# CSP block with Winograd convolutions and self-attention bottlenecks

A Trainium2 kernel in Tile, and a series of changes to it. Each change is traced through the code, then its result is given.

The input holds B = 8 images of 512 channels and 32 by 32 pixels, and the kernel runs `cv1`, N = 2 attention bottlenecks and `cv2` on each, with C = 256 and NM = 2 channel chunks. TensorE does every product into PSUM; ScalarE applies batch norm, `Tanh` and `Exp`; VectorE finishes SiLU as `(tanh(h) + 1) * h` with h half of the batch norm output, so `sh` and `bh` carry a factor 0.5. The 3x3 convolutions are Winograd products whose transforms leave a factor 48, which the 1/48 on the `bn_m1` columns of `sh` removes. `attention_fast` takes `Exp` without a maximum and stores all row sums in `sums_all`; at the end a range test on them decides whether a loop with `attention_general` recomputes everything. Tiles of one tag share `bufs` slots, semaphores are generated from the accesses, and `tc.issue_after` adds order on one engine's queue.

## The inputs

The reference program's inputs, by name, type and shape:

~~~text
x: float32 [8, 512, 32, 32]
L0_conv_cv1_w: float32 [512, 512, 1, 1]
L0_conv_cv1_bn: float32 [4, 512]
L0_conv_cv2_w: float32 [512, 1024, 1, 1]
L0_conv_cv2_bn: float32 [4, 512]
L0_conv_m_cv1_w: float32 [2, 256, 256, 3, 3]
L0_conv_m_cv1_bn: float32 [2, 4, 256]
L0_conv_m_qkv_w: float32 [2, 768, 256, 1, 1]
L0_conv_m_rw: float32 [2, 1, 4, 64, 1, 32]
L0_conv_m_rh: float32 [2, 1, 4, 64, 32, 1]
L0_conv_m_cv2_w: float32 [2, 256, 256, 1, 1]
L0_conv_m_cv2_bn: float32 [2, 4, 256]
~~~

## The kernel

This version passes the check below.

~~~python
from contextlib import ExitStack
from types import SimpleNamespace
import concourse.bass as bass
import concourse.tile as tile
from concourse import mybir
from concourse._compat import with_exitstack
from concourse.bass import ts
from concourse.masks import make_identity
F32 = mybir.dt.float32
I32 = mybir.dt.int32
AF = mybir.ActivationFunctionType
ALU = mybir.AluOpType
AX = mybir.AxisListType
PSUM = bass.MemoryType.PSUM
PE = mybir.EngineType.PE
P = 128
BN_EPS = 1e-3
GN_EPS = 1e-5
GROUP = 16
HD = 64
SUM_MAX, SUM_MIN = 1e18, 1e-18
@with_exitstack
def kernel_body(
    ctx: ExitStack,
    tc: tile.TileContext,
    x: bass.AP,
    cv1_w: bass.AP,
    cv1_bn: bass.AP,
    cv2_w: bass.AP,
    cv2_bn: bass.AP,
    m_cv1_w: bass.AP,
    m_cv1_bn: bass.AP,
    m_qkv_w: bass.AP,
    m_rw: bass.AP,
    m_rh: bass.AP,
    m_cv2_w: bass.AP,
    m_cv2_bn: bass.AP,
    out: bass.AP,
):
    nc = tc.nc
    B, C1, HW = x.shape
    C2 = out.shape[1]
    N, C = m_cv1_w.shape[:2]
    F = m_rw.shape[2]
    NX = C1 // P
    NM = C // P
    NO = C2 // P
    NJ = HW // P
    HALF = 512
    NH = HW // HALF
    ROWS = HALF // F
    SCALE = HD**-0.5
    NT, NW = F // 4, F // 2
    PAIRS = 3
    NC = 4
    const = ctx.enter_context(tc.tile_pool(name="const", bufs=1))
    fast = ctx.enter_context(ExitStack())
    act = fast.enter_context(tc.tile_pool(name="act", bufs=1))
    def load_x(pool, b, c, bufs):
        xt = pool.tile([P, HW], F32, tag="x", name="x", bufs=bufs)
        src = x[b, ts(c, P), :] if isinstance(b, int) else x[bass.ds(b, 1), ts(c, P), :][0]
        nc.sync.dma_start(xt, src)
        return xt
    xs = [load_x(act, 0, c, NX) for c in range(NX)]
    def ring(shape, name):
        return const.tile(shape, F32, tag="u", name=name, bufs=5)
    def load_w1():
        w = ring([P, NX, 2 * C], "w1")
        nc.sync.dma_start(w, cv1_w.rearrange("(k p) o -> p k o", p=P))
        return w
    def load_w2():
        nk = (2 + N) * NM // 2
        ws = [ring([P, nk, C2], f"w2_{i}") for i in range(2)]
        for i, w in enumerate(ws):
            nc.sync.dma_start(w, cv2_w[ts(i, nk * P), :].rearrange("(k p) o -> p k o", p=P))
        return ws
    w1 = load_w1()
    bn_chunks = []
    def bn_slot(src, n):
        at = len(bn_chunks)
        for c in range(n):
            bn_chunks.append(src[ts(c, P), :])
        return at
    bn_cv1 = bn_slot(cv1_bn, NX)
    bn_m1 = [bn_slot(m_cv1_bn[n], NM) for n in range(N)]
    bn_m2 = [bn_slot(m_cv2_bn[n], NM) for n in range(N)]
    bn_cv2 = bn_slot(cv2_bn, NO)
    NBN = len(bn_chunks)
    bnp = const.tile([P, NBN, 4], F32, name="bnp")
    for i, src in enumerate(bn_chunks):
        nc.gpsimd.dma_start(bnp[:, i, :], src)
    qkv_sb = const.tile([P, N, NM, 3 * C], F32, name="qkv_sb")
    m2_sb = const.tile([P, N, NM, C], F32, name="m2_sb")
    rw_sb = const.tile([P, N, NM, F], F32, name="rw_sb")
    rh_sb = const.tile([P, N, NM, F], F32, name="rh_sb")
    def load_bottleneck(n):
        nc.sync.dma_start(qkv_sb[:, n], m_qkv_w[n].rearrange("(k p) o -> p k o", p=P))
        nc.sync.dma_start(rw_sb[:, n], m_rw[n].rearrange("(k p) f -> p k f", p=P))
        nc.sync.dma_start(rh_sb[:, n], m_rh[n].rearrange("(k p) f -> p k f", p=P))
        nc.sync.dma_start(m2_sb[:, n], m_cv2_w[n].rearrange("(k p) o -> p k o", p=P))
    ident = const.tile([P, P], F32, name="ident")
    make_identity(nc, ident)
    ones = const.tile([P, HD], F32, name="ones")
    nc.gpsimd.memset(ones, 1.0)
    gmat = const.tile([P, P // GROUP, GROUP], F32, name="gmat")
    nc.gpsimd.memset(gmat, 1.0 / GROUP)
    nc.gpsimd.affine_select(
        out=gmat, in_=gmat, compare_op=ALU.is_ge, fill=0.0, base=0,
        pattern=[[-GROUP, P // GROUP], [0, GROUP]], channel_multiplier=1,
    )
    nc.gpsimd.affine_select(
        out=gmat, in_=gmat, compare_op=ALU.is_ge, fill=0.0, base=GROUP - 1,
        pattern=[[GROUP, P // GROUP], [0, GROUP]], channel_multiplier=-1,
    )
    gmat = gmat.rearrange("p g c -> p (g c)")
    mhalf = const.tile([P, max(NBN, NX)], F32, name="mhalf")
    nc.gpsimd.memset(mhalf, -0.5)
    ypad = []
    for n in range(N + 1):
        yp = const.tile([P, NM, F + 2, F], F32, name=f"ypad{n}")
        for c in range(NM):
            nc.gpsimd.memset(yp[:, c, 0, :], 0.0)
            nc.gpsimd.memset(yp[:, c, F + 1, :], 0.0)
        ypad.append(yp)
    sh = const.tile([P, NBN], F32, name="sh")
    bh = const.tile([P, NBN], F32, name="bh")
    rstd = const.tile([P, NBN], F32, name="rstd")
    nc.vector.tensor_scalar(rstd, bnp[:, :, 3], BN_EPS, None, ALU.add)
    nc.gpsimd.tensor_tensor(rstd, rstd, mhalf[:, :NBN], ALU.pow)
    nc.vector.scalar_tensor_tensor(sh, bnp[:, :, 0], 0.5, rstd, ALU.mult, ALU.mult)
    nc.vector.tensor_tensor(bh, bnp[:, :, 2], sh, ALU.mult)
    nc.vector.scalar_tensor_tensor(bh, bnp[:, :, 1], 0.5, bh, ALU.mult, ALU.subtract)
    for at in bn_m1:
        nc.vector.tensor_scalar(sh[:, at : at + NM], sh[:, at : at + NM], 1 / 48, None, ALU.mult)
    u_dram = [
        [[tc.dram_tile([P, NM, 2, NC, P], F32, name=f"u{n}{oc}{i}") for i in range(PAIRS)] for oc in range(NM)]
        for n in range(N)
    ]
    def new_u(name):
        return ring([P, NM, 2, NC, P], name)
    def make_u(n, oc, k, us, tag, raw_tag, bufs=(1, 1)):
        raw = act.tile([P, 9, P], F32, tag=raw_tag, name="raw", bufs=bufs[1])
        nc.sync.dma_start(raw, m_cv1_w[n, ts(k, P), :, ts(oc, P)])
        g0, g1, g2 = (raw[:, 3 * r : 3 * r + 3, :] for r in range(3))
        tmp = act.tile([P, 5, 3, P], F32, tag=tag, name="u_tmp", bufs=bufs[0])
        both, other, rows = tmp[:, 0], tmp[:, 1], tmp[:, 2:4]
        stt, tt = nc.vector.scalar_tensor_tensor, nc.vector.tensor_tensor
        for i in range(PAIRS):
            if i == 0:
                nc.scalar.mul(other, g1, -4.0)
                tt(both, g0, g2, ALU.add)
                stt(rows[:, 0], both, -4.0, other, ALU.mult, ALU.add)
                stt(rows[:, 1], both, -4.0, other, ALU.mult, ALU.subtract)
            elif i == 1:
                stt(both, g2, 4.0, g0, ALU.mult, ALU.add)
                stt(rows[:, 0], g1, 2.0, both, ALU.mult, ALU.add)
                stt(rows[:, 1], g1, -2.0, both, ALU.mult, ALU.add)
            else:
                nc.scalar.mul(rows[:, 0], g0, 6.0)
                nc.scalar.mul(rows[:, 1], g2, 24.0)
            u = us[i][:, k]
            c0, c1, c2 = (rows[:, :, c, :] for c in range(3))
            ends = tmp[:, 4, 0:2, :]
            tt(ends, c0, c2, ALU.add)
            tt(u[:, :, 1, :], ends, c1, ALU.add)
            tt(u[:, :, 2, :], ends, c1, ALU.subtract)
            nc.scalar.mul(u[:, :, 0, :], c0, 2.0)
            nc.scalar.mul(u[:, :, 3, :], c2, 2.0)
            if k == NM - 1:
                nc.gpsimd.dma_start(u_dram[n][oc][i], us[i])
    def load_u(n, oc, i):
        u = new_u("u")
        nc.sync.dma_start(u, u_dram[n][oc][i])
        return u
    NSUM = B * N * NM * NH
    QP = 2 * HALF // P
    sums_all = const.tile([P, NSUM, QP], F32, name="sums_all")
    def img(ap):
        return ap.rearrange("p (h w) -> p h w", w=F)
    def inner(yp, c, half):
        return yp[:, c, 1 + half * ROWS : 1 + (half + 1) * ROWS, :].rearrange("p h w -> p (h w)")
    def stages(act, small, ps_big, ps_av, n_pt):
        def silu_parts(ps, k):
            h = act.tile([P, HALF], F32, tag="h", name="h", bufs=2)
            t = act.tile([P, HALF], F32, tag="t", name="t", bufs=2)
            nc.scalar.activation(h, ps, AF.Identity, scale=sh[:, k : k + 1], bias=bh[:, k : k + 1])
            nc.scalar.activation(t, h, AF.Tanh)
            return h, t
        def silu(dst, ps, k):
            h, t = silu_parts(ps, k)
            nc.vector.scalar_tensor_tensor(dst, t, 1.0, h, ALU.add, ALU.mult)
        def conv1x1(w_of, rhs_of, nk, ks=None, ps=None):
            if ps is None:
                ps = ps_big.tile([P, NH, HALF], F32, tag="big", name="ps")
            for k in range(nk) if ks is None else ks:
                for half in range(NH):
                    nc.tensor.matmul(
                        ps[:, half, :], w_of(k), rhs_of(k, half), start=(k == 0), stop=(k == nk - 1)
                    )
            return ps
        def tiles_in(yp):
            stt, tt = nc.vector.scalar_tensor_tensor, nc.vector.tensor_tensor
            vs, ecs = [], []
            for i in range(PAIRS):
                v_all = act.tile([P, NM, 2, NC, NT * NW], F32, tag="pt", name="v_in", bufs=n_pt)
                for k in range(NM):
                    y = yp[:, k]
                    def rows(a, n=1, step=1):
                        return bass.AP(
                            tensor=y.tensor, offset=y[:, a : a + 1, :].offset,
                            ap=[y.ap[0], [4 * F, NT], [step * F, n], [1, F]],
                        )
                    def flat(ap):
                        return ap.rearrange("p t a w -> p t (a w)")
                    def tmp(tag):
                        return act.tile([P, NT, 2, F], F32, tag=tag, name="w_tmp", bufs=2)
                    e = act.tile([P, 2, NT, F + 2], F32, tag="acc", name="w_rows", bufs=2)
                    nc.gpsimd.memset(e[:, :, :, 0:1], 0.0)
                    nc.gpsimd.memset(e[:, :, :, F + 1 : F + 2], 0.0)
                    to = [e[:, r, :, 1 : F + 1] for r in range(2)]
                    if i == 0:
                        ba = tmp("rs")
                        stt(flat(ba), flat(rows(1, 2)), -4.0, flat(rows(3, 2)), ALU.mult, ALU.add)
                        tt(to[0], ba[:, :, 1], ba[:, :, 0], ALU.add)
                        tt(to[1], ba[:, :, 1], ba[:, :, 0], ALU.subtract)
                    elif i == 1:
                        ec = tmp("wt")
                        ecs.append(ec)
                        tt(flat(ec), flat(rows(3, 2)), flat(rows(1, 2)), ALU.subtract)
                        stt(to[0], ec[:, :, 0], 2.0, ec[:, :, 1], ALU.mult, ALU.add)
                        stt(to[1], ec[:, :, 0], -2.0, ec[:, :, 1], ALU.mult, ALU.add)
                    else:
                        ec, g = ecs[k], tmp("rs")
                        tt(g, rows(0, 2, 5), rows(2, 2), ALU.subtract)
                        stt(to[0], g[:, :, 0], 4.0, ec[:, :, 1], ALU.mult, ALU.add)
                        stt(to[1], ec[:, :, 0], -4.0, g[:, :, 1], ALU.mult, ALU.add)
                    v = v_all[:, k].rearrange("p r c (t j) -> p r t j c", j=NW)
                    def pairs_of(a):
                        return e[:, :, :, a : a + F].rearrange("p r t (j b) -> p r t j b", b=2)
                    mid = pairs_of(1)
                    tt(v[..., 1], mid[..., 0], mid[..., 1], ALU.add)
                    tt(v[..., 2], mid[..., 1], mid[..., 0], ALU.subtract)
                    tt(v[..., 0::3], pairs_of(0), pairs_of(2), ALU.subtract)
                vs.append(v_all)
            return vs
        def columns_out(r, ps):
            m2 = act.tile([P, 2, NT * NW], F32, tag="h", name="m2", bufs=2)
            nc.scalar.copy(m2, ps[:, :, 2, :])
            nc.vector.tensor_tensor(r[..., 0], ps[:, :, 1, :], m2, ALU.add)
            nc.vector.tensor_tensor(r[..., 1], ps[:, :, 1, :], m2, ALU.subtract)
            nc.vector.tensor_tensor(r[..., 0], ps[:, :, 0, :], r[..., 0], ALU.add)
            nc.vector.scalar_tensor_tensor(r[..., 1], ps[:, :, 3, :], -1.0, r[..., 1], ALU.mult, ALU.add)
        def rows_out(dst, r12, r34, ends):
            sd = act.tile([P, 2, 2, NT * F], F32, tag="acc", name="sd", bufs=2)
            s_, d_, big_s, big_d = sd[:, 0, 0], sd[:, 0, 1], sd[:, 1, 0], sd[:, 1, 1]
            stt, tt = nc.vector.scalar_tensor_tensor, nc.vector.tensor_tensor
            def tiles(ap):
                return ap.rearrange("p (t w) -> p t w", w=F)
            def to(r):
                return dst.rearrange("p (t r w) -> p r t w", r=4, w=F)[:, r]
            def first():
                for i, rr in enumerate((r12, r34)):
                    tt(sd[:, i, 0], rr[:, 0], rr[:, 1], ALU.add)
                    tt(sd[:, i, 1], rr[:, 0], rr[:, 1], ALU.subtract)
                stt(to(1), tiles(big_d), 2.0, tiles(d_), ALU.mult, ALU.add)
                stt(to(2), tiles(big_s), 4.0, tiles(s_), ALU.mult, ALU.add)
            def last():
                tt(ends, ends, sd[:, 0], ALU.add)
                tt(to(0), tiles(ends[:, 0]), tiles(big_s), ALU.add)
                stt(to(3), tiles(big_d), 8.0, tiles(ends[:, 1]), ALU.mult, ALU.add)
            return first, last
        def gn_stats(mv, c, xt):
            st = small.tile([P, NH, 6], F32, tag="st", name="st")
            for half in range(NH):
                nc.vector.bn_stats(st[:, half, :], xt[:, ts(half, HALF)])
            nc.vector.bn_aggr(mv[:, c, :], st.rearrange("p a b -> p (a b)"))
        def gn_mean(mv):
            ps = ps_big.tile([P, NX], F32, tag="big", name="gm_ps")
            nc.tensor.matmul(ps, gmat, mv[:, :, 0], start=True, stop=True)
            gm = small.tile([P, NX], F32, tag="gm", name="gm")
            dev = small.tile([P, NX], F32, tag="dev", name="dev")
            nc.vector.tensor_copy(gm, ps)
            nc.vector.tensor_tensor(dev, mv[:, :, 0], gm, ALU.subtract)
            nc.vector.tensor_tensor(dev, dev, dev, ALU.mult)
            nc.vector.tensor_tensor(dev, dev, mv[:, :, 1], ALU.add)
            return gm, dev
        def gn_rstd(dev):
            ps = ps_big.tile([P, NX], F32, tag="big", name="gv_ps")
            nc.tensor.matmul(ps, gmat, dev, start=True, stop=True)
            gr = small.tile([P, NX], F32, tag="gr", name="gr")
            nc.vector.tensor_scalar(gr, ps, GN_EPS, None, ALU.add)
            nc.gpsimd.tensor_tensor(gr, gr, mhalf[:, :NX], ALU.pow)
            return gr
        def group_norm(xts):
            mv = small.tile([P, NX, 2], F32, tag="mv", name="mv", bufs=2)
            def stats(cs):
                for c in cs:
                    gn_stats(mv, c, xts[c])
            def apply(cs, gm, gr):
                for c in cs:
                    last = nc.vector.tensor_scalar(
                        xts[c], xts[c], gm[:, c : c + 1], gr[:, c : c + 1], ALU.subtract, ALU.mult
                    )
                return last
            stats(range(NX // 2))
            yield
            stats(range(NX // 2, NX))
            gm, dev = gn_mean(mv)
            yield
            gr = gn_rstd(dev)
            apply(range(NX // 2), gm, gr)
            yield
            yield apply(range(NX // 2, NX), gm, gr)
        def project(n, z):
            q = act.tile([P, NM, HW], F32, tag="q", name="q")
            kr = act.tile([P, NM, HW], F32, tag="k", name="kr")
            vT = act.tile([P, NJ, C], F32, tag="v", name="vT")
            def qk(c):
                for which in (1, 0):
                    o = which * C + c * P
                    ps = conv1x1(
                        lambda k: qkv_sb[:, n, k, o : o + P], lambda k, half: z[:, k, ts(half, HALF)], NM
                    )
                    for half in range(NH):
                        if which == 0:
                            nc.scalar.copy(q[:, c, ts(half, HALF)], ps[:, half, :])
                            continue
                        dst = img(kr[:, c, ts(half, HALF)])
                        rw = rw_sb[:, n, c, :].unsqueeze(1).to_broadcast([P, ROWS, F])
                        rh = rh_sb[:, n, c, ts(half, ROWS)].unsqueeze(2).to_broadcast([P, ROWS, F])
                        nc.vector.tensor_tensor(dst, img(ps[:, half, :]), rw, ALU.add)
                        nc.vector.tensor_tensor(dst, dst, rh, ALU.add)
            qk(0)
            per = NH * HALF // C
            for j0 in range(0, NJ, per):
                ps = ps_big.tile([P, per, C], F32, tag="big", name="v_ps")
                for j in range(per):
                    for k in range(NM):
                        nc.tensor.matmul(
                            ps[:, j, :], z[:, k, ts(j0 + j, P)], qkv_sb[:, n, k, 2 * C : 3 * C],
                            start=(k == 0), stop=(k == NM - 1),
                        )
                for g in range(0, per, per // NH):
                    nc.scalar.copy(vT[:, j0 + g : j0 + g + per // NH, :], ps[:, g : g + per // NH, :])
            for c in range(1, NM):
                qk(c)
            return q, kr, vT
        def attention_fast(n, z, at, behind):
            q, kr, vT = project(n, z)
            ao = act.tile([P, NM, HW], F32, tag="z", name="ao")
            groups = [(c, half) for c in range(NM) for half in range(NH)]
            steps = [(g, j) for g in range(len(groups)) for j in range(NJ)]
            PAIR = 2
            pairs = [steps[i : i + PAIR] for i in range(0, len(steps), PAIR)]
            pts, accs, avs = {}, {}, {}
            def logits(pair):
                g, j0 = pair[0]
                c, half = groups[g]
                pt = act.tile([P, PAIR, 2, HALF], F32, tag="pt", name="pt", bufs=n_pt)
                pts[pair[0]] = pt
                for i, (_, j) in enumerate(pair):
                    ps = ps_big.tile([P, 2, HALF], F32, tag="big", name="l_ps")
                    for hd in range(2):
                        r = slice(hd * HD, (hd + 1) * HD)
                        for kh in range(2):
                            o = j * P + kh * HD
                            nc.tensor.matmul(
                                ps[kh * HD : (kh + 1) * HD, hd, :], kr[r, c, o : o + HD],
                                q[r, c, ts(half, HALF)], start=True, stop=True,
                            )
                    nc.scalar.activation(pt[:, i], ps, AF.Exp, scale=SCALE)
                if j0 == 0:
                    accs[g] = act.tile([P, 2, HALF], F32, tag="acc", name="acc", bufs=2)
                    return nc.vector.tensor_tensor(accs[g], pt[:, 0], pt[:, 1], ALU.add)
                for i in range(PAIR):
                    ins = nc.vector.tensor_tensor(accs[g], accs[g], pt[:, i], ALU.add)
                return ins
            def times_v(pair):
                g, j0 = pair[0]
                c, half = groups[g]
                pt = pts.pop(pair[0])
                if j0 == 0:
                    avs[g] = ps_av.tile([P, 2, HALF], F32, tag="av", name="av_ps")
                for i, (_, j) in enumerate(pair):
                    for kh in range(2):
                        r = slice(kh * HD, (kh + 1) * HD)
                        for hd in range(2):
                            o = c * P + hd * HD
                            nc.tensor.matmul(
                                avs[g][hd * HD : (hd + 1) * HD, kh, :], vT[r, j, o : o + HD],
                                pt[r, i, hd, :], start=(j == 0), stop=(j == NJ - 1),
                            )
                if j0 + PAIR == NJ:
                    av = avs.pop(g)
                    dst = ao[:, c, ts(half, HALF)]
                    nc.scalar.copy(dst, av[:, 0])
                    nc.vector.tensor_tensor(dst, av[:, 1], dst, ALU.add)
            def sums(g):
                ps = ps_big.tile([P, 2, HALF], F32, tag="big", name="s_ps")
                acc = accs.pop(g)
                for kh in range(2):
                    r = slice(kh * HD, (kh + 1) * HD)
                    for hd in range(2):
                        nc.tensor.matmul(
                            ps[hd * HD : (hd + 1) * HD, kh, :], ones[r], acc[r, hd, :],
                            start=True, stop=True,
                        )
                s_dram = tc.dram_tile([2, 2, HALF], F32, name=f"s_dram{at + g}")
                rows = [act.tile([P, HALF], F32, tag=t, name="s_row", bufs=2) for t in ("h", "t")]
                for kh, row in enumerate(rows):
                    nc.scalar.copy(row, ps[:, kh, :])
                    for hd in range(2):
                        nc.sync.dma_start(s_dram[kh, hd : hd + 1, :], row[hd * HD : hd * HD + 1, :])
                return ps, rows, s_dram
            def total(g, s_dram):
                cs = small.tile([P, 2, QP], F32, tag="cs", name="cs", bufs=2)
                nc.sync.dma_start(cs, s_dram.rearrange("k h (i r) -> (h i) k r", r=QP))
                nc.vector.tensor_tensor(sums_all[:, at + g, :], cs[:, 0], cs[:, 1], ALU.add)
                return sums_all[:, at + g, :]
            def spread(g, s_dram):
                rs = act.tile([P, HALF], F32, tag="rs", name="rs", bufs=2)
                rc = small.tile([P, QP], F32, tag="rc", name="rc", bufs=2)
                nc.vector.reciprocal(rc, total(g, s_dram))
                r_dram = tc.dram_tile([2, HALF], F32, name=f"r_dram{at + g}")
                nc.sync.dma_start(r_dram.rearrange("h (i r) -> (h i) r", r=QP), rc)
                for hd in range(2):
                    nc.sync.dma_start(
                        rs[hd * HD : (hd + 1) * HD, :], r_dram[hd : hd + 1, :].to_broadcast([HD, HALF])
                    )
                return rs
            def scale(g, rs):
                c, half = groups[g]
                dst = ao[:, c, ts(half, HALF)]
                nc.vector.tensor_tensor(dst, dst, rs, ALU.mult)
            NQ = NJ // PAIR
            s_drams, rss = {}, {}
            for i in range(len(pairs) + 1):
                if i < len(pairs):
                    added = logits(pairs[i])
                    g, at_q = divmod(i, NQ)
                    with tc.issue_after(added.ins):
                        if at_q == NQ - 2 and g > 0:
                            rss[g - 1] = spread(g - 1, s_drams[g - 1])
                        if at_q == 0 and g > 1:
                            scale(g - 2, rss.pop(g - 2))
                if i > 0:
                    times_v(pairs[i - 1])
                    g, j0 = pairs[i - 1][0]
                    if j0 == 0:
                        if g > 0:
                            s_drams[g - 1] = sums(g - 1)[2]
                        with tc.issue_after(added.ins):
                            behind.get(g, lambda: None)()
            with tc.issue_after(added.ins):
                behind.get(len(groups), lambda: None)()
            g = len(groups) - 1
            ps, rows, s_dram = sums(g)
            with tc.issue_after(added.ins):
                behind.get(len(groups) + 1, lambda: None)()
            scale(g - 1, rss.pop(g - 1))
            rs = act.tile([P, HALF], F32, tag="rs", name="rs", bufs=2)
            nc.vector.tensor_tensor(rs, ps[:, 1, :], rows[0], ALU.add)
            nc.vector.reciprocal(rs, rs)
            scale(g, rs)
            return ao, lambda: total(g, s_dram)
        def attention_general(n, z):
            IB = 256
            NIB = HW // IB
            NIC = IB // P
            q, kr, vT = project(n, z)
            ao = act.tile([P, NM, HW], F32, tag="z", name="ao")
            for c in range(NM):
                for ib in range(NIB):
                    sums = small.tile([P, NIC, 2], F32, tag="sums", name="sums")
                    pts = [act.tile([P, NJ, IB], F32, tag="pt", name="gpt", bufs=n_pt) for _ in range(2)]
                    for ic in range(NIC):
                        i0 = ib * IB + ic * P
                        for hd in range(2):
                            r = slice(hd * HD, (hd + 1) * HD)
                            ps = ps_big.tile([P, NH, HALF], F32, tag="big", name="l_ps")
                            for half in range(NH):
                                nc.tensor.matmul(
                                    ps[:, half, :], q[r, c, i0 : i0 + P], kr[r, c, ts(half, HALF)],
                                    start=True, stop=True,
                                )
                            nm = small.tile([P, 1], F32, tag="nm", name="nm")
                            flat = ps.rearrange("p a b -> p (a b)")
                            nc.vector.tensor_reduce(nm, flat, AX.X, ALU.max, negate=True)
                            nc.vector.tensor_scalar(nm, nm, SCALE, None, ALU.mult)
                            e = act.tile([P, HW], F32, tag="e", name="e", bufs=1)
                            nc.scalar.activation(
                                e, flat, AF.Exp, bias=nm, scale=SCALE, accum_out=sums[:, ic, hd : hd + 1]
                            )
                            for g in range(0, NJ, 4):
                                tp = ps_av.tile([P, 4, P], F32, tag="av", name="tp")
                                for j in range(4):
                                    nc.tensor.transpose(tp[:, j, :], e[:, ts(g + j, P)], ident)
                                nc.vector.tensor_copy(pts[hd][:, g : g + 4, ts(ic, P)], tp)
                    ri = small.tile([P, NIC, 2], F32, tag="ri", name="ri")
                    nc.vector.reciprocal(ri, sums)
                    rb = small.tile([P, NIC, 2, HD], F32, tag="rb", name="rb", bufs=2)
                    nc.gpsimd.tensor_copy(rb, ri.unsqueeze(3).to_broadcast([P, NIC, 2, HD]))
                    ps = ps_av.tile([P, 2, IB], F32, tag="av", name="av_ps")
                    for ic in range(NIC):
                        nc.tensor.matmul(
                            ps[:, 1, ts(ic, P)], rb[:, ic].rearrange("p a b -> p (a b)"), ident,
                            start=True, stop=True,
                        )
                    for hd in range(2):
                        for j in range(NJ):
                            o = c * P + hd * HD
                            nc.tensor.matmul(
                                ps[hd * HD : (hd + 1) * HD, 0, :], vT[:, j, o : o + HD], pts[hd][:, j, :],
                                start=(j == 0), stop=(j == NJ - 1),
                            )
                    rs = small.tile([P, IB], F32, tag="rs", name="rs", bufs=2)
                    nc.scalar.copy(rs, ps[:, 1, :])
                    nc.vector.tensor_tensor(ao[:, c, ts(ib, IB)], ps[:, 0, :], rs, ALU.mult)
            return ao
        def cv1(w, xts, y0, y1, ocs):
            for oc in ocs:
                ps = conv1x1(lambda k: w[:, k, ts(oc, P)], lambda k, half: xts[k][:, ts(half, HALF)], NX)
                for half in range(NH):
                    dst = y0[:, oc, ts(half, HALF)] if oc < NM else inner(y1, oc - NM, half)
                    silu(dst, ps[:, half, :], bn_cv1 + oc)
        def conv3x3(n, vs, u_of):
            z = act.tile([P, NM, HW], F32, tag="z", name="z")
            for oc in range(NM):
                us = u_of(oc)
                r = act.tile([P, 2, 2, NT * NW, 2], F32, tag="acc", name="r_mid", bufs=2)
                ends = act.tile([P, 2, NT * NW, 2], F32, tag="rs", name="r_ends", bufs=2)
                rs = (r[:, 0], r[:, 1], ends)
                flat = [a.rearrange("p r q o -> p r (q o)") for a in rs]
                first, last = rows_out(z[:, oc, :], *flat)
                for i in range(PAIRS):
                    ps = ps_big.tile([P, 2, NC, NT * NW], F32, tag="big", name="c3_ps")
                    for row in range(2):
                        for col in range(NC):
                            for k in range(NM):
                                nc.tensor.matmul(
                                    ps[:, row, col, :], us[i][:, k, row, col, :], vs[i][:, k, row, col, :],
                                    start=(k == 0), stop=(k == NM - 1),
                                )
                    columns_out(rs[i], ps)
                    if i == 1:
                        first()
                last()
                for half in range(NH):
                    part = z[:, oc, ts(half, HALF)]
                    silu(part, part, bn_m1[n] + oc)
            return z
        def m2(n, ao, yi, dst_of):
            pss = [ps_big.tile([P, NH, HALF], F32, tag="big", name="m2_ps") for _ in range(NM)]
            for half in range(NH):
                for oc in range(NM):
                    for k in range(NM):
                        nc.tensor.matmul(
                            pss[oc][:, half, :], m2_sb[:, n, k, ts(oc, P)], ao[:, k, ts(half, HALF)],
                            start=(k == 0), stop=(k == NM - 1),
                        )
            for half in range(NH):
                for oc in range(NM):
                    h, t = silu_parts(pss[oc][:, half, :], bn_m2[n] + oc)
                    nc.vector.scalar_tensor_tensor(t, t, 1.0, h, ALU.add, ALU.mult)
                    last = nc.vector.tensor_tensor(dst_of(oc, half), t, inner(yi, oc, half), ALU.add)
            return last
        def cv2_products(w2, ys, oc, ks, ps=None):
            def cat(k, half):
                part, c = divmod(k, NM)
                if part in (1, 2):
                    return inner(ys[part], c, half)
                return ys[part][:, c, ts(half, HALF)]
            nk = (2 + N) * NM
            return conv1x1(lambda k: w2[2 * k // nk][:, k % (nk // 2), ts(oc, P)], cat, nk, ks, ps)
        def cv2(b, w2, ys, begun=None):
            def rows_of(dram, oc, half):
                if isinstance(b, int):
                    return dram[b, ts(oc, P), ts(half, HALF)]
                return dram[bass.ds(b, 1), ts(oc, P), ts(half, HALF)][0]
            def residual(oc, half):
                t = act.tile([P, HALF], F32, tag="xr", name="x_res", bufs=2)
                nc.gpsimd.dma_start(t, rows_of(x, oc, half))
                return t
            pieces = [(oc, half) for oc in range(NO) for half in range(NH)]
            res = [residual(*pieces[0]), residual(*pieces[1])]
            for i, (oc, half) in enumerate(pieces):
                if half == 0:
                    ks = range((2 + N) * NM)
                    if i == 0 and begun is not None:
                        ps = cv2_products(w2, ys, oc, ks[-NM:], begun)
                    else:
                        ps = cv2_products(w2, ys, oc, ks)
                h, t = silu_parts(ps[:, half, :], bn_cv2 + oc)
                nc.vector.scalar_tensor_tensor(t, t, 1.0, h, ALU.add, ALU.mult)
                nc.vector.tensor_tensor(t, t, res.pop(0), ALU.add)
                q = nc.sync if isinstance(b, int) and i + 2 >= len(pieces) and b == B - 1 else nc.gpsimd
                q.dma_start(rows_of(out, oc, half), t)
                if i + 2 < len(pieces):
                    res.append(residual(*pieces[i + 2]))
        return SimpleNamespace(**locals())
    small = fast.enter_context(tc.tile_pool(name="small", bufs=4))
    ps_big = fast.enter_context(tc.tile_pool(name="ps_big", bufs=3, space=PSUM))
    ps_av = fast.enter_context(tc.tile_pool(name="ps_av", bufs=1, space=PSUM))
    s = stages(act, small, ps_big, ps_av, 3)
    def new_y0():
        return act.tile([P, NM, HW], F32, tag="y0", name="y0", bufs=2)
    Y0S, Y1S = range(NM), range(NM, 2 * NM)
    us = {}
    def make_all(n, oc):
        for i in range(PAIRS):
            us[oc, i] = new_u("u_new")
        for k in range(NM):
            make_u(n, oc, k, [us[oc, i] for i in range(PAIRS)], "q", "kv"[k])
    with tc.issue_after([*s.group_norm(xs)][-1].ins):
        make_all(0, 0)
    y0 = new_y0()
    s.cv1(w1, xs, y0, ypad[0], [*Y1S, *Y0S])
    vs = s.tiles_in(ypad[0])
    load_bottleneck(0)
    nxt = None
    for b in range(B):
        more = b + 1 < B
        y1, y1n, y2 = ypad[b % 2], ypad[(b + 1) % 2], ypad[N]
        def u_of(n):
            def of(oc):
                if b == 0 and (oc, 0) not in us:
                    make_all(n, oc)
                return [us.pop((oc, i)) if (oc, i) in us else load_u(n, oc, i) for i in range(PAIRS)]
            return of
        z = s.conv3x3(0, vs, u_of(0))
        if b == 0:
            load_bottleneck(1)
        if more:
            xs = [load_x(act, b + 1, c, NX) for c in range(NX)]
        norm = s.group_norm(xs) if more else iter(())
        groups = iter(range(NM * NH))
        def ahead():
            nonlocal w1
            g = next(groups)
            next(norm, None)
            if g == 0:
                if more:
                    w1 = load_w1()
                for at in ((0, 0), (0, 1), (0, 2), (1, 0)):
                    if b > 0:
                        us[at] = load_u(1, *at)
                    elif at[0] == 0:
                        us[at] = new_u("u_new")
            if b == 0 and g < NM:
                make_u(1, 0, g, [us[0, i] for i in range(PAIRS)], "y0", "pt", (2, 3))
        def first():
            nonlocal nxt
            if more:
                nxt = new_y0()
                s.cv1(w1, xs, nxt, y1n, Y1S[: NM // 2])
        def second():
            if more:
                s.cv1(w1, xs, nxt, y1n, Y1S[NM // 2 :])
        NG = NM * NH
        ao, check = s.attention_fast(0, z, b * N * NM * NH, {**{g: ahead for g in range(NG)}, NG: first, NG + 1: second})
        last = s.m2(0, ao, y1, lambda oc, half: inner(y2, oc, half))
        if more:
            s.cv1(w1, xs, nxt, y1n, Y0S)
        vs = s.tiles_in(y2)
        with tc.issue_after(last.ins):
            check()
        z = s.conv3x3(1, vs, u_of(1))
        w2 = begun = None
        def ahead():
            nonlocal w2
            w2 = load_w2()
            if more:
                for i in range(PAIRS):
                    us[0, i] = load_u(0, 0, i)
        def first():
            nonlocal begun
            begun = s.cv2_products(w2, (y0, y1, y2), 0, range(N * NM))
        def second():
            s.cv2_products(w2, (y0, y1, y2), 0, range(N * NM, (1 + N) * NM), begun)
        ao, check = s.attention_fast(1, z, (b * N + 1) * NM * NH, {1: ahead, NG: first, NG + 1: second})
        ylast = act.tile([P, NM, HW], F32, tag="v", name="ylast")
        last = s.m2(1, ao, y2, lambda oc, half: ylast[:, oc, ts(half, HALF)])
        with tc.issue_after(last.ins):
            check()
            if more:
                vs = s.tiles_in(y1n)
        s.cv2(b, w2, (y0, y1, y2, ylast), begun)
        y0 = nxt
    ends = const.tile([P, 2], F32, name="ends")
    flat_sums = sums_all.rearrange("p a b -> p (a b)")
    nc.vector.tensor_reduce(ends[:, 0:1], flat_sums, AX.X, ALU.max)
    nc.vector.tensor_reduce(ends[:, 1:2], flat_sums, AX.X, ALU.min)
    good = const.tile([P, 1], F32, name="good")
    nc.vector.tensor_scalar(ends[:, 0:1], ends[:, 0:1], SUM_MAX, None, ALU.is_lt)
    nc.vector.tensor_scalar(ends[:, 1:2], ends[:, 1:2], SUM_MIN, None, ALU.is_gt)
    nc.vector.tensor_tensor(good, ends[:, 0:1], ends[:, 1:2], ALU.mult)
    g_ps = ps_av.tile([1, 1], F32, tag="av", name="g_ps")
    nc.tensor.matmul(g_ps, good, ones[:, 0:1], start=True, stop=True)
    n_good = const.tile([1, 1], I32, name="n_good")
    nc.vector.tensor_copy(n_good, g_ps)
    fast.close()
    held = nc.values_load(n_good[0:1, 0:1])
    with tc.If(held < P):
        with ExitStack() as gs:
            g_act = gs.enter_context(tc.tile_pool(name="g_act", bufs=1))
            g_small = gs.enter_context(tc.tile_pool(name="g_small", bufs=4))
            g_big = gs.enter_context(tc.tile_pool(name="g_big", bufs=2, space=PSUM))
            g_av = gs.enter_context(tc.tile_pool(name="g_av", bufs=2, space=PSUM))
            g = stages(g_act, g_small, g_big, g_av, 3)
            with tc.For_i(0, B, 1) as b:
                xts = [load_x(g_act, b, c, NX) for c in range(NX)]
                for _ in g.group_norm(xts):
                    pass
                g_y0 = g_act.tile([P, NM, HW], F32, tag="y0", name="y0")
                g.cv1(load_w1(), xts, g_y0, ypad[0], range(2 * NM))
                yi = ypad[0]
                for n in range(N):
                    z = g.conv3x3(n, g.tiles_in(yi), lambda oc: [load_u(n, oc, i) for i in range(PAIRS)])
                    ao = g.attention_general(n, z)
                    if n + 1 < N:
                        g.m2(n, ao, yi, lambda oc, half: inner(ypad[N], oc, half))
                        yi = ypad[N]
                g_last = g_act.tile([P, NM, HW], F32, tag="v", name="ylast")
                g.m2(N - 1, ao, yi, lambda oc, half: g_last[:, oc, ts(half, HALF)])
                g.cv2(b, load_w2(), (g_y0, ypad[0], ypad[N], g_last))
_ORDER = [
    "x", "cv1_w", "cv1_bn", "cv2_w", "cv2_bn", "m_cv1_w", "m_cv1_bn", "m_qkv_w", "m_rw", "m_rh",
    "m_cv2_w", "m_cv2_bn",
]
def _laid_out(inputs):
    import numpy as np
    a = {k.removeprefix("L0_conv_"): np.asarray(v) for k, v in inputs.items()}
    b, c1, f, _ = a["x"].shape
    n, c = a["m_cv1_w"].shape[:2]
    a["x"] = a["x"].reshape(b, c1, f * f)
    for k in ("cv1_w", "cv2_w"):
        a[k] = a[k][:, :, 0, 0].T
    for k in ("m_qkv_w", "m_cv2_w"):
        a[k] = a[k][:, :, :, 0, 0].transpose(0, 2, 1)
    a["m_cv1_w"] = a["m_cv1_w"].transpose(0, 2, 3, 4, 1).reshape(n, c, 9, c)
    for k in ("cv1_bn", "cv2_bn"):
        a[k] = a[k].T
    for k in ("m_cv1_bn", "m_cv2_bn"):
        a[k] = a[k].transpose(0, 2, 1)
    for k in ("m_rw", "m_rh"):
        a[k] = a[k].reshape(n, c, f)
    return {k: np.ascontiguousarray(a[k]) for k in _ORDER}
def kernel(**inputs):
    import concourse.bacc as bacc
    from concourse.bass_utils import run_bass_kernel_spmd
    shape = tuple(inputs["x"].shape)
    laid = _laid_out(inputs)
    nc = bacc.Bacc("TRN2", target_bir_lowering=False, num_devices=1)
    arrays, args = {}, []
    for name in _ORDER:
        a = laid[name]
        arrays[f"in_{name}_dram"] = a
        args.append(
            nc.dram_tensor(f"in_{name}_dram", a.shape, mybir.dt.from_np(a.dtype), kind="ExternalInput").ap()
        )
    flat = (shape[0], shape[1], shape[2] * shape[3])
    args.append(nc.dram_tensor("out_0_dram", flat, F32, kind="ExternalOutput").ap())
    with tile.TileContext(nc) as tc:
        kernel_body(tc, *args)
    r = run_bass_kernel_spmd(nc, [arrays], core_ids=[0])
    return r.results[0]["out_0_dram"].reshape(shape)
~~~

## The check

Each version is built for the chip and then run in the instruction-level simulator with its race detector on. The run must end, and the outputs must be finite and agree with the reference within bounds. A version can fail by a data race (a PSUM bank conflict among them), a semaphore race, a deadlock, NaN or inf, wrong values, a read of memory that it has not written, or a refusal by the build. The simulator fills memory that was never written with NaN and refuses most reads of bytes that still belong to an earlier tile. Tile gives a tile its slot at its first write; tiles of one tag take their slots in the order in which the code first writes them, while other ready work may be reordered; a deadlock over slots is found when the kernel is built.

## Change 1, to the kernel above

~~~diff
--- before.py
+++ after.py
@@ -122,14 +122,16 @@
             nc.gpsimd.memset(yp[:, c, 0, :], 0.0)
             nc.gpsimd.memset(yp[:, c, F + 1, :], 0.0)
         ypad.append(yp)
+    spare = const.tile([P, 1], F32, name="spare")
+    nc.gpsimd.memset(spare, 0.0)
     sh = const.tile([P, NBN], F32, name="sh")
     bh = const.tile([P, NBN], F32, name="bh")
     rstd = const.tile([P, NBN], F32, name="rstd")
     nc.vector.tensor_scalar(rstd, bnp[:, :, 3], BN_EPS, None, ALU.add)
     nc.gpsimd.tensor_tensor(rstd, rstd, mhalf[:, :NBN], ALU.pow)
-    nc.vector.scalar_tensor_tensor(sh, bnp[:, :, 0], 0.5, rstd, ALU.mult, ALU.mult)
+    nc.vector.tensor_tensor(sh, bnp[:, :, 0], rstd, ALU.mult)
     nc.vector.tensor_tensor(bh, bnp[:, :, 2], sh, ALU.mult)
-    nc.vector.scalar_tensor_tensor(bh, bnp[:, :, 1], 0.5, bh, ALU.mult, ALU.subtract)
+    nc.vector.tensor_tensor(bh, bnp[:, :, 1], bh, ALU.subtract)
     for at in bn_m1:
         nc.vector.tensor_scalar(sh[:, at : at + NM], sh[:, at : at + NM], 1 / 48, None, ALU.mult)
     u_dram = [
@@ -180,15 +182,10 @@
     def inner(yp, c, half):
         return yp[:, c, 1 + half * ROWS : 1 + (half + 1) * ROWS, :].rearrange("p h w -> p (h w)")
     def stages(act, small, ps_big, ps_av, n_pt):
-        def silu_parts(ps, k):
-            h = act.tile([P, HALF], F32, tag="h", name="h", bufs=2)
-            t = act.tile([P, HALF], F32, tag="t", name="t", bufs=2)
-            nc.scalar.activation(h, ps, AF.Identity, scale=sh[:, k : k + 1], bias=bh[:, k : k + 1])
-            nc.scalar.activation(t, h, AF.Tanh)
-            return h, t
-        def silu(dst, ps, k):
-            h, t = silu_parts(ps, k)
-            nc.vector.scalar_tensor_tensor(dst, t, 1.0, h, ALU.add, ALU.mult)
+        def silu(dst, src, k):
+            return nc.scalar.activation(dst, src, AF.Silu, scale=sh[:, k : k + 1], bias=bh[:, k : k + 1])
+        def table_of(func):
+            nc.scalar.activation(spare, spare, func)
         def conv1x1(w_of, rhs_of, nk, ks=None, ps=None):
             if ps is None:
                 ps = ps_big.tile([P, NH, HALF], F32, tag="big", name="ps")
@@ -368,7 +365,10 @@
                                 ps[kh * HD : (kh + 1) * HD, hd, :], kr[r, c, o : o + HD],
                                 q[r, c, ts(half, HALF)], start=True, stop=True,
                             )
-                    nc.scalar.activation(pt[:, i], ps, AF.Exp, scale=SCALE)
+                    exp = nc.scalar.activation(pt[:, i], ps, AF.Exp, scale=SCALE)
+                if pair is pairs[-1]:
+                    with tc.issue_after(exp.ins):
+                        table_of(AF.Silu)
                 if j0 == 0:
                     accs[g] = act.tile([P, 2, HALF], F32, tag="acc", name="acc", bufs=2)
                     return nc.vector.tensor_tensor(accs[g], pt[:, 0], pt[:, 1], ALU.add)
@@ -547,7 +547,9 @@
                 last()
                 for half in range(NH):
                     part = z[:, oc, ts(half, HALF)]
-                    silu(part, part, bn_m1[n] + oc)
+                    last_silu = silu(part, part, bn_m1[n] + oc)
+            with tc.issue_after(last_silu.ins):
+                table_of(AF.Exp)
             return z
         def m2(n, ao, yi, dst_of):
             pss = [ps_big.tile([P, NH, HALF], F32, tag="big", name="m2_ps") for _ in range(NM)]
@@ -560,8 +562,8 @@
                         )
             for half in range(NH):
                 for oc in range(NM):
-                    h, t = silu_parts(pss[oc][:, half, :], bn_m2[n] + oc)
-                    nc.vector.scalar_tensor_tensor(t, t, 1.0, h, ALU.add, ALU.mult)
+                    t = act.tile([P, HALF], F32, tag="t", name="t", bufs=2)
+                    silu(t, pss[oc][:, half, :], bn_m2[n] + oc)
                     last = nc.vector.tensor_tensor(dst_of(oc, half), t, inner(yi, oc, half), ALU.add)
             return last
         def cv2_products(w2, ys, oc, ks, ps=None):
@@ -590,8 +592,8 @@
                         ps = cv2_products(w2, ys, oc, ks[-NM:], begun)
                     else:
                         ps = cv2_products(w2, ys, oc, ks)
-                h, t = silu_parts(ps[:, half, :], bn_cv2 + oc)
-                nc.vector.scalar_tensor_tensor(t, t, 1.0, h, ALU.add, ALU.mult)
+                t = act.tile([P, HALF], F32, tag="t", name="t", bufs=2)
+                silu(t, ps[:, half, :], bn_cv2 + oc)
                 nc.vector.tensor_tensor(t, t, res.pop(0), ALU.add)
                 q = nc.sync if isinstance(b, int) and i + 2 >= len(pieces) and b == B - 1 else nc.gpsimd
                 q.dma_start(rows_of(out, oc, half), t)
~~~

The change replaces the `Identity`/`Tanh` pair with one `AF.Silu`, drops the 0.5 from `sh` and `bh`, and adds `table_of` calls that apply `AF.Exp` or `AF.Silu` to `spare` in place. Two things are to be checked: whether every reader of `sh` and `bh` wants the unhalved affine, and whether the value in `spare` stays finite over all the `table_of` calls.

`sh` becomes gamma times `rstd`, and `bh` becomes `bnp[:, :, 1]` minus mean times `sh`: the whole batch norm. The 1/48 on the `bn_m1` columns cancels the factor that `make_u` leaves in `z`, 24 over rows and 2 over columns. The readers are the `silu` calls of `cv1`, `conv3x3`, `m2` and `cv2`, each now one `AF.Silu` on that affine. The first place holds.

`spare` starts at 0, and each `table_of` reads what the previous one wrote. `conv3x3` ends with `table_of(AF.Exp)` and the last pair of `attention_fast` with `table_of(AF.Silu)`, so the two alternate, two of each per image. The Exp values run 1, exp(0.731) = 2.08, exp(1.85) = 6.33 and exp(6.32) = 557, and Silu returns 557 unchanged in effect.

The fifth Exp, in the first `conv3x3` of the third image, takes exp(557). fp32 ends near exp(88.7), so `spare` becomes inf in all its rows. `table_of` is the only reader of `spare`, so a chip's `out` would not be harmed; the simulator's demand for finite values is broken.

Verdict: it produces NaN or inf.

Result: the version produced NaN or inf.

~~~text
NonfiniteError: dt.float32@spare_120_set:[[1, 128], [1, 1]]_acted has 128 nonfinite elements, 100%
~~~

## Change 2, to the kernel above

~~~diff
--- before.py
+++ after.py
@@ -122,14 +122,16 @@
             nc.gpsimd.memset(yp[:, c, 0, :], 0.0)
             nc.gpsimd.memset(yp[:, c, F + 1, :], 0.0)
         ypad.append(yp)
+    spare = const.tile([P, 1], F32, name="spare")
+    nc.gpsimd.memset(spare, 0.0)
     sh = const.tile([P, NBN], F32, name="sh")
     bh = const.tile([P, NBN], F32, name="bh")
     rstd = const.tile([P, NBN], F32, name="rstd")
     nc.vector.tensor_scalar(rstd, bnp[:, :, 3], BN_EPS, None, ALU.add)
     nc.gpsimd.tensor_tensor(rstd, rstd, mhalf[:, :NBN], ALU.pow)
-    nc.vector.scalar_tensor_tensor(sh, bnp[:, :, 0], 0.5, rstd, ALU.mult, ALU.mult)
+    nc.vector.tensor_tensor(sh, bnp[:, :, 0], rstd, ALU.mult)
     nc.vector.tensor_tensor(bh, bnp[:, :, 2], sh, ALU.mult)
-    nc.vector.scalar_tensor_tensor(bh, bnp[:, :, 1], 0.5, bh, ALU.mult, ALU.subtract)
+    nc.vector.tensor_tensor(bh, bnp[:, :, 1], bh, ALU.subtract)
     for at in bn_m1:
         nc.vector.tensor_scalar(sh[:, at : at + NM], sh[:, at : at + NM], 1 / 48, None, ALU.mult)
     u_dram = [
@@ -180,15 +182,10 @@
     def inner(yp, c, half):
         return yp[:, c, 1 + half * ROWS : 1 + (half + 1) * ROWS, :].rearrange("p h w -> p (h w)")
     def stages(act, small, ps_big, ps_av, n_pt):
-        def silu_parts(ps, k):
-            h = act.tile([P, HALF], F32, tag="h", name="h", bufs=2)
-            t = act.tile([P, HALF], F32, tag="t", name="t", bufs=2)
-            nc.scalar.activation(h, ps, AF.Identity, scale=sh[:, k : k + 1], bias=bh[:, k : k + 1])
-            nc.scalar.activation(t, h, AF.Tanh)
-            return h, t
-        def silu(dst, ps, k):
-            h, t = silu_parts(ps, k)
-            nc.vector.scalar_tensor_tensor(dst, t, 1.0, h, ALU.add, ALU.mult)
+        def silu(dst, src, k):
+            return nc.scalar.activation(dst, src, AF.Silu, scale=sh[:, k : k + 1], bias=bh[:, k : k + 1])
+        def table_of(func):
+            nc.scalar.activation(spare, spare, func)
         def conv1x1(w_of, rhs_of, nk, ks=None, ps=None):
             if ps is None:
                 ps = ps_big.tile([P, NH, HALF], F32, tag="big", name="ps")
@@ -560,8 +557,8 @@
                         )
             for half in range(NH):
                 for oc in range(NM):
-                    h, t = silu_parts(pss[oc][:, half, :], bn_m2[n] + oc)
-                    nc.vector.scalar_tensor_tensor(t, t, 1.0, h, ALU.add, ALU.mult)
+                    t = act.tile([P, HALF], F32, tag="t", name="t", bufs=2)
+                    silu(t, pss[oc][:, half, :], bn_m2[n] + oc)
                     last = nc.vector.tensor_tensor(dst_of(oc, half), t, inner(yi, oc, half), ALU.add)
             return last
         def cv2_products(w2, ys, oc, ks, ps=None):
@@ -590,8 +587,8 @@
                         ps = cv2_products(w2, ys, oc, ks[-NM:], begun)
                     else:
                         ps = cv2_products(w2, ys, oc, ks)
-                h, t = silu_parts(ps[:, half, :], bn_cv2 + oc)
-                nc.vector.scalar_tensor_tensor(t, t, 1.0, h, ALU.add, ALU.mult)
+                t = act.tile([P, HALF], F32, tag="t", name="t", bufs=2)
+                silu(t, ps[:, half, :], bn_cv2 + oc)
                 nc.vector.tensor_tensor(t, t, res.pop(0), ALU.add)
                 q = nc.sync if isinstance(b, int) and i + 2 >= len(pieces) and b == B - 1 else nc.gpsimd
                 q.dma_start(rows_of(out, oc, half), t)
~~~

The change computes SiLU with one `AF.Silu` activation in place of `Identity`, `Tanh` and a vector product, drops the 0.5 from `sh` and `bh`, and defines `spare` and `table_of`. Two things are to be checked: whether every use of `sh` and `bh` feeds `AF.Silu` the full affine, and whether the tiles of tags `h` and `t` still get their slots in written order.

With u the batch norm output, `sh` is now gamma times `rstd` and `bh` is beta minus mean times `sh`, so scale and bias give u itself. `silu` is called from `cv1`, `conv3x3`, `m2` and `cv2`, each with its own column of `sh` and `bh`. In `conv3x3` the input `z` holds 48 times the convolution and its `sh` columns hold the 1/48. `AF.Silu` of u equals the former `(tanh(u/2) + 1) * u/2`, so all four stages keep their function.

Tag `t` now serves `rows[1]` in `sums` and the tiles of `m2` and `cv2`; tag `h` serves `rows[0]` and the `m2` tile of `columns_out`. The last readers are two DMAs into `s_dram` for each of the rows, one VectorE add in `m2`, one output DMA in `cv2`, and two VectorE operations in `columns_out`. The last group's `rows[0]` waits for the add into `rs`; the `behind` work before it, `cv1` or `cv2_products`, writes neither tag. Each release therefore hangs only on instructions written before the tag's next first write, and two slots suffice.

Verdict: it passes the check.

Result: the version passed the check.

## Change 3, on top of change 2

~~~diff
--- before.py
+++ after.py
@@ -123,7 +123,8 @@
             nc.gpsimd.memset(yp[:, c, F + 1, :], 0.0)
         ypad.append(yp)
     spare = const.tile([P, 1], F32, name="spare")
-    nc.gpsimd.memset(spare, 0.0)
+    zero = const.tile([P, 1], F32, name="zero")
+    nc.gpsimd.memset(zero, 0.0)
     sh = const.tile([P, NBN], F32, name="sh")
     bh = const.tile([P, NBN], F32, name="bh")
     rstd = const.tile([P, NBN], F32, name="rstd")
@@ -185,7 +186,7 @@
         def silu(dst, src, k):
             return nc.scalar.activation(dst, src, AF.Silu, scale=sh[:, k : k + 1], bias=bh[:, k : k + 1])
         def table_of(func):
-            nc.scalar.activation(spare, spare, func)
+            nc.scalar.activation(spare, zero, func)
         def conv1x1(w_of, rhs_of, nk, ks=None, ps=None):
             if ps is None:
                 ps = ps_big.tile([P, NH, HALF], F32, tag="big", name="ps")
@@ -365,7 +366,10 @@
                                 ps[kh * HD : (kh + 1) * HD, hd, :], kr[r, c, o : o + HD],
                                 q[r, c, ts(half, HALF)], start=True, stop=True,
                             )
-                    nc.scalar.activation(pt[:, i], ps, AF.Exp, scale=SCALE)
+                    exp = nc.scalar.activation(pt[:, i], ps, AF.Exp, scale=SCALE)
+                if pair is pairs[-1]:
+                    with tc.issue_after(exp.ins):
+                        table_of(AF.Silu)
                 if j0 == 0:
                     accs[g] = act.tile([P, 2, HALF], F32, tag="acc", name="acc", bufs=2)
                     return nc.vector.tensor_tensor(accs[g], pt[:, 0], pt[:, 1], ALU.add)
@@ -544,7 +548,9 @@
                 last()
                 for half in range(NH):
                     part = z[:, oc, ts(half, HALF)]
-                    silu(part, part, bn_m1[n] + oc)
+                    last_silu = silu(part, part, bn_m1[n] + oc)
+            with tc.issue_after(last_silu.ins):
+                table_of(AF.Exp)
             return z
         def m2(n, ao, yi, dst_of):
             pss = [ps_big.tile([P, NH, HALF], F32, tag="big", name="m2_ps") for _ in range(NM)]
~~~

The change adds a zeroed tile `zero`, makes `table_of` read it and write `spare`, and calls `table_of` after the last `Exp` of `attention_fast` and the last SiLU of `conv3x3`. Two things are to be checked: whether `table_of` reads only written memory whose value stays fixed over all calls, and whether the `issue_after` edges from `exp.ins` and `last_silu.ins` leave a schedulable order.

`nc.gpsimd.memset(zero, 0.0)` writes all of `zero` during set-up, and `table_of` is `nc.scalar.activation(spare, zero, func)`. The read of `zero` is ordered behind the memset by the tracked dependency, and `zero` has no second writer. Each Exp call stores exp(0) = 1 and each Silu call stores 0, whatever `spare` held. Both tiles live in `const`, which is entered on `ctx` and stays open after `fast.close()`, so the calls of `conv3x3` in the fallback read valid memory too.

`exp` is the second of the two Exp activations of `pairs[-1]`, and `silu` returns its activation, so `last_silu` is the final one of the last `oc` and `half`. Each `issue_after` block traces one ScalarE instruction, and its edge goes back to a ScalarE instruction traced just before it. Edges that all point to earlier instructions close no circle. `spare` and `zero` have their own tags in a pool with `bufs=1` and are never reallocated, so these calls ask for no slot of `act`.

Verdict: it passes the check.

Result: the version passed the check.

## Change 4, on top of change 3

~~~diff
--- before.py
+++ after.py
@@ -366,10 +366,7 @@
                                 ps[kh * HD : (kh + 1) * HD, hd, :], kr[r, c, o : o + HD],
                                 q[r, c, ts(half, HALF)], start=True, stop=True,
                             )
-                    exp = nc.scalar.activation(pt[:, i], ps, AF.Exp, scale=SCALE)
-                if pair is pairs[-1]:
-                    with tc.issue_after(exp.ins):
-                        table_of(AF.Silu)
+                    nc.scalar.activation(pt[:, i], ps, AF.Exp, scale=SCALE)
                 if j0 == 0:
                     accs[g] = act.tile([P, 2, HALF], F32, tag="acc", name="acc", bufs=2)
                     return nc.vector.tensor_tensor(accs[g], pt[:, 0], pt[:, 1], ALU.add)
~~~

The change removes the `table_of(AF.Silu)` call and its `issue_after` block from `logits`, keeping the `table_of(AF.Exp)` call in `conv3x3`. Two things are to be checked: whether every later `AF.Silu` yields right values without that earlier call, and whether no remaining instruction needs the removed write of `spare` or the name `exp`.

Each later `silu`, in `m2`, `cv2`, `cv1` and `conv3x3`, names `AF.Silu` itself and takes its own input with columns of `sh` and `bh`. The removed call computed silu of `zero` into `spare`, which is an operand of none of them. The page "ScalarE: Activation LUTs" of the Trainium skill states that a pass of the compiler back end puts a table load before every activation that needs one. The first real Silu after the Exps therefore gets its own load, and the removed call governed only when that load happened. The values are right without it.

`spare` is now written by `table_of(AF.Exp)` alone, at the end of each `conv3x3`. That instruction reads `zero`, filled by `nc.gpsimd.memset(zero, 0.0)`, and a write needs no earlier write of its target. The name `exp` was read once, as `exp.ins` in the removed block. The Exp results still go into `pt`, whose readers, the adds into `accs[g]` and the matmuls of `times_v`, are ordered behind them by the tracked data dependency.

Verdict: it passes the check.

Result: the version passed the check.

## Change 5, on top of change 3

~~~diff
--- before.py
+++ after.py
@@ -186,7 +186,7 @@
         def silu(dst, src, k):
             return nc.scalar.activation(dst, src, AF.Silu, scale=sh[:, k : k + 1], bias=bh[:, k : k + 1])
         def table_of(func):
-            nc.scalar.activation(spare, zero, func)
+            nc.scalar.activation(spare, spare, func)
         def conv1x1(w_of, rhs_of, nk, ks=None, ps=None):
             if ps is None:
                 ps = ps_big.tile([P, NH, HALF], F32, tag="big", name="ps")
~~~

The change makes `table_of` read `spare` as well as write it, where it read `zero` before. Two things are to be checked: whether `spare` has been written before the first `table_of` reads it, and whether the value carried in `spare` stays finite through the later `AF.Exp` and `AF.Silu` calls.

In the version it starts from, the only memset for this pair of tiles is `nc.gpsimd.memset(zero, 0.0)`; the line of `spare` is a bare `const.tile([P, 1], F32, name="spare")`. The writes of `spare` are the outputs of `table_of` itself. The first such call closes `conv3x3(0, vs, u_of(0))` for `b == 0`, ahead of the first `attention_fast`.

There `nc.scalar.activation(spare, spare, func)` needs its 128 input elements before it can produce an output, and the `issue_after` edge only places it behind `last_silu`, which wrote `z`. So the read meets bytes of `spare` that no instruction has filled, and the simulator refuses it.

The second place is faulty as well: even from a start of 0 the alternation gives Exp values 1, 2.08, 6.33 and 557, and the fifth Exp overflows in the third image. The very first call stops the run before that. `table_of` is the only reader of `spare`, so on a chip the stray value would not reach `out`; only the simulator's rule is broken.

Verdict: it reads memory that it has not written, or goes out of bounds.

Result: the version read memory that it had not written, or went out of bounds.

~~~text
RuntimeError: Attempt to read data for sbuf tensor spare_120 (id: 23) accessed memory that's uninitialized
~~~

## Change 6, on top of change 3

~~~diff
--- before.py
+++ after.py
@@ -548,9 +548,7 @@
                 last()
                 for half in range(NH):
                     part = z[:, oc, ts(half, HALF)]
-                    last_silu = silu(part, part, bn_m1[n] + oc)
-            with tc.issue_after(last_silu.ins):
-                table_of(AF.Exp)
+                    silu(part, part, bn_m1[n] + oc)
             return z
         def m2(n, ao, yi, dst_of):
             pss = [ps_big.tile([P, NH, HALF], F32, tag="big", name="m2_ps") for _ in range(NM)]
~~~

The change removes the `table_of(AF.Exp)` call and its `issue_after` block from `conv3x3`, keeping the `table_of(AF.Silu)` call in `logits`. Two things are to be checked: whether the `AF.Exp` activations in `attention_fast` and `attention_general` are right without that earlier call, and whether nothing left in `conv3x3` or elsewhere needs `last_silu` or that write of `spare`.

The Exp of `attention_fast` reads `l_ps` from PSUM with `scale=SCALE`, and that of `attention_general` reads `flat` with `bias=nm` and writes its sum through `accum_out`. Neither has `spare` among its operands. The page "ScalarE: Activation LUTs" of the Trainium skill states that a back-end pass places a table load before every activation that needs one, so the first Exp after the SiLUs of `conv3x3` gets its load itself. The removed call computed exp of `zero` and decided only how early that load came; the exponentials keep their values.

`last_silu` was assigned in the loop and read as `last_silu.ins` in the removed block only. `silu(part, part, bn_m1[n] + oc)` still writes `z` in place, and `project` waits for those writes through its reads of `z`. The first write of `spare` is now `table_of(AF.Silu)` in `logits`, which reads `zero`, filled by `nc.gpsimd.memset(zero, 0.0)`. Its edge to `exp.ins` joins two ScalarE instructions traced one after the other, so the order stays feasible.

Verdict: it passes the check.

Result: the version passed the check.

## Change 7, to the kernel above

~~~diff
--- before.py
+++ after.py
@@ -560,8 +560,8 @@
                         )
             for half in range(NH):
                 for oc in range(NM):
-                    h, t = silu_parts(pss[oc][:, half, :], bn_m2[n] + oc)
-                    nc.vector.scalar_tensor_tensor(t, t, 1.0, h, ALU.add, ALU.mult)
+                    t = act.tile([P, HALF], F32, tag="t", name="t", bufs=2)
+                    silu(t, pss[oc][:, half, :], bn_m2[n] + oc)
                     last = nc.vector.tensor_tensor(dst_of(oc, half), t, inner(yi, oc, half), ALU.add)
             return last
         def cv2_products(w2, ys, oc, ks, ps=None):
~~~

The change has `m2` allocate its own tile of tag `t` and call `silu` into it, instead of calling `silu_parts` and combining the parts in place. Two things are to be checked: whether the inner and outer tiles of tag `t` obtain two slots in the order of their first writes, and whether `silu` leaves in `t` the same value the in-place product gave.

The line `t = act.tile(...)` in `m2` takes no slot by itself. Inside `silu`, `silu_parts` first writes an `h` with `Identity` and an inner `t` with `Tanh`, and then the VectorE product reads both and makes the first write of the outer `t`. At that moment tag `t` holds inner and outer, which is two tiles in two slots. The product is the inner tile's last reader, so the next `Tanh` takes that slot. The outer tile is last read by `nc.vector.tensor_tensor(dst_of(oc, half), t, inner(yi, oc, half), ALU.add)`, written before the next call's product, which takes the slot then. All four trips of the loop wait only on earlier instructions, and tag `h` needs one slot per trip.

`sh` and `bh` keep the 0.5, so h is half of the batch norm output u. `silu` stores `(tanh(u/2) + 1) * u/2`, which is u times sigmoid(u). The in-place form applied the same ALU operations, 1.0, `ALU.add` and `ALU.mult`, to the same `h` and `t`, so the add with `inner(yi, oc, half)` receives the same value.

Verdict: it passes the check.

Result: the version passed the check.

## Change 8, on top of change 2

~~~diff
--- before.py
+++ after.py
@@ -129,9 +129,9 @@
     rstd = const.tile([P, NBN], F32, name="rstd")
     nc.vector.tensor_scalar(rstd, bnp[:, :, 3], BN_EPS, None, ALU.add)
     nc.gpsimd.tensor_tensor(rstd, rstd, mhalf[:, :NBN], ALU.pow)
-    nc.vector.tensor_tensor(sh, bnp[:, :, 0], rstd, ALU.mult)
+    nc.vector.scalar_tensor_tensor(sh, bnp[:, :, 0], 0.5, rstd, ALU.mult, ALU.mult)
     nc.vector.tensor_tensor(bh, bnp[:, :, 2], sh, ALU.mult)
-    nc.vector.tensor_tensor(bh, bnp[:, :, 1], bh, ALU.subtract)
+    nc.vector.scalar_tensor_tensor(bh, bnp[:, :, 1], 0.5, bh, ALU.mult, ALU.subtract)
     for at in bn_m1:
         nc.vector.tensor_scalar(sh[:, at : at + NM], sh[:, at : at + NM], 1 / 48, None, ALU.mult)
     u_dram = [
~~~

The change puts the factor 0.5 back into the computation of `sh` and `bh`, with `silu` still a single `AF.Silu` activation. Two things are to be checked: whether the scale and bias that `AF.Silu` reads are those of the full batch norm, and whether the later 1/48 factor on the `bn_m1` columns of `sh` still matches what `conv3x3` leaves in `z`.

`sh` becomes 0.5 times gamma times `rstd`. `bh` first becomes mean times that `sh`, then 0.5 times beta minus it, so scale and bias together give u/2, half of the batch norm output u. In the version it starts from, `silu` is `nc.scalar.activation(dst, src, AF.Silu, ...)`, which applies the whole SiLU to what the affine gives. Each stage now yields silu(u/2): for u = 4 that is 1.76 where 3.93 is wanted. A halved affine belongs to the form `(tanh(h) + 1) * h`, which this `silu` does not compute.

`z` carries 48 times the convolution, 24 from the rows and 2 from the columns of `make_u`, and the 1/48 on the `bn_m1` columns takes away exactly that. The second place is consistent, but it does not restore the missing factor 2.

The fault enters at `cv1`, `conv3x3`, `m2` and `cv2` alike. Positive values shrink and negative ones stay above -0.28, so everything stays finite. `cv2` finally adds `x` to silu(u/2) of already wrong inputs and sends that `t` to `out`, which therefore disagrees with the reference.

Verdict: it gives wrong values.

Result: the version gave wrong values.

~~~text
output 0 (8, 512, 32, 32): relative error 5.450e-01 (under 2e-2 is asked for); farthest at (5, 275, 2, 12): 2.422222137451172 for 10.360746383666992
~~~
